# A change to a kernel

A Trainium2 kernel in raw Bass for eight cores. Each change is traced through the code before it is run; then its result is given, and at the end why.

## The inputs

From the reference program:

~~~python
kernel_name = 'mk_macaron_d1_jaxref_1024_54a90f'
def setup_inputs(seed: int = 0):
    np.random.seed(seed)
    _w = jnp.asarray
    def _L0_attn_setup():
        import jax, jax.numpy as jnp
        import numpy as np
        D_IN = 1024
        D_ATT = 1024
        D_OUT = 1024
        N, S = (8, 4096)
        key = jax.random.key(seed)
        ks = jax.random.split(key, 5)
        sc_in = 1.0 / np.sqrt(D_IN)
        sc_att = 1.0 / np.sqrt(D_ATT)
        return {'x': jax.random.normal(ks[0], (N, S, D_IN), dtype=jnp.float32), 'Wq': jax.random.normal(ks[1], (D_IN, D_ATT), dtype=jnp.float32) * sc_in, 'bq': jnp.zeros((D_ATT,), dtype=jnp.float32), 'Wk': jax.random.normal(ks[2], (D_IN, D_ATT), dtype=jnp.float32) * sc_in, 'bk': jnp.zeros((D_ATT,), dtype=jnp.float32), 'Wv': jax.random.normal(ks[3], (D_IN, D_ATT), dtype=jnp.float32) * sc_in, 'bv': jnp.zeros((D_ATT,), dtype=jnp.float32), 'Wo': jax.random.normal(ks[4], (D_ATT, D_OUT), dtype=jnp.float32) * sc_att, 'bo': jnp.zeros((D_OUT,), dtype=jnp.float32)}
    _L0_attn_in = _L0_attn_setup()
    def _L0_ffn_setup():
        import jax, jax.numpy as jnp
        import numpy as np
        D_MODEL = 1024
        key = jax.random.key(seed)
        k_x, k_w, k_a1, k_a2 = jax.random.split(key, 4)
        x = jax.random.normal(k_x, (4, 2048, D_MODEL), dtype=jnp.float32)
        weight = jax.random.normal(k_w, (D_MODEL, D_MODEL), dtype=jnp.float32) * 0.02
        aux_weight1 = jax.random.normal(k_a1, (D_MODEL, D_MODEL), dtype=jnp.float32) * 0.02
        aux_weight2 = jax.random.normal(k_a2, (D_MODEL, D_MODEL), dtype=jnp.float32) * 0.02
        bias = jnp.zeros((D_MODEL,), dtype=jnp.float32)
        return {'x': x, 'weight': weight, 'aux_weight1': aux_weight1, 'aux_weight2': aux_weight2, 'bias': bias}
    _L0_ffn_in = _L0_ffn_setup()
    _d = {
        "L0_attn_x": _L0_attn_in["x"],
        "L0_attn_Wq": _L0_attn_in["Wq"],
        "L0_attn_bq": _L0_attn_in["bq"],
        "L0_attn_Wk": _L0_attn_in["Wk"],
        "L0_attn_bk": _L0_attn_in["bk"],
        "L0_attn_Wv": _L0_attn_in["Wv"],
        "L0_attn_bv": _L0_attn_in["bv"],
        "L0_attn_Wo": _L0_attn_in["Wo"],
        "L0_attn_bo": _L0_attn_in["bo"],
        "L0_ffn_weight": _L0_ffn_in["weight"],
        "L0_ffn_aux_weight1": _L0_ffn_in["aux_weight1"],
        "L0_ffn_aux_weight2": _L0_ffn_in["aux_weight2"],
        "L0_ffn_bias": _L0_ffn_in["bias"],
    }
    _x0 = _d["L0_attn_x"]
    _d["L0_attn_x"] = jax.random.normal(jax.random.fold_in(jax.random.key(seed), 1), (32, 2048, 1024), dtype=_x0.dtype)
    del _x0
    return _d
~~~

## The kernel

This version passes the check below.

~~~python
import numpy as np
import concourse.bass as bass
import concourse.mybir as mybir
from concourse.bass_utils import run_bass_kernel_spmd
F32 = mybir.dt.float32
BF16 = mybir.dt.bfloat16
AF = mybir.ActivationFunctionType
ALU = mybir.AluOpType
AX = mybir.AxisListType
NCORES = 8
SEQ_PER_CORE = 4
S_LEN = 2048
D = 1024
TILE = 512
NT = SEQ_PER_CORE * S_LEN // TILE
NB = 4 * NT
TPS = S_LEN // TILE
NCH = D // 128
def build_program():
    nc = bass.Bass("TRN2", target_bir_lowering=False)
    x_d = nc.dram_tensor("x", [SEQ_PER_CORE * S_LEN, D], F32, kind="ExternalInput").ap()
    wt_d = nc.dram_tensor("Wt", [D, D], F32, kind="ExternalInput").ap()
    a1_d = nc.dram_tensor("A1", [D, D], F32, kind="ExternalInput").ap()
    a2_d = nc.dram_tensor("A2", [D, D], F32, kind="ExternalInput").ap()
    wq_d = nc.dram_tensor("Wq", [D, D], F32, kind="ExternalInput").ap()
    wk_d = nc.dram_tensor("Wk", [D, D], F32, kind="ExternalInput").ap()
    wv_d = nc.dram_tensor("Wv", [D, D], F32, kind="ExternalInput").ap()
    wo_d = nc.dram_tensor("Wo", [D, D], F32, kind="ExternalInput").ap()
    bcol_d = {n: nc.dram_tensor(n, [128, NCH], F32, kind="ExternalInput").ap() for n in ("bq", "bk", "bv")}
    brow_d = {n: nc.dram_tensor(n, [D], F32, kind="ExternalInput").ap() for n in ("bo", "bfn")}
    ibf_d = nc.dram_tensor("Ibf", [128, 128], BF16, kind="ExternalInput").ap()
    out_d = nc.dram_tensor("out", [SEQ_PER_CORE * S_LEN, D], F32, kind="ExternalOutput").ap()
    y1sp = nc.dram_tensor("y1sp", [NT, 128, 4 * D], F32, kind="Internal").ap()
    u2sp = nc.dram_tensor("u2sp", [NT, 128, 4 * D], BF16, kind="Internal").ap()
    def sb(name, cols, dt=F32):
        return nc.alloc_sbuf_tensor(name, [128, cols], dt).ap()
    Mb = sb("Mb", NCH * D, BF16)
    W1 = sb("W1", NCH * D, BF16)
    W2 = sb("W2", NCH * D, BF16)
    W3 = sb("W3", NCH * D, BF16)
    XR = [sb(f"xr{i}", 4 * D) for i in range(3)]
    BF, BO = sb("BF", D), sb("BO", D)
    Tr = [sb(f"tr{i}", D) for i in range(4)]
    U = [sb(f"u{i}", D, BF16) for i in range(4)]
    UF = [sb(f"uf{i}", D, BF16) for i in range(4)]
    U2F = [sb(f"u2f{i}", 4 * D, BF16) for i in range(2)]
    ER = [sb(f"er{i}", TILE) for i in range(4)]
    RR = [sb(f"rr{i}", TILE) for i in range(4)]
    Vb = [sb(f"vb{i}", 4 * D, BF16) for i in range(2)]
    ibf = sb("ibf", 128, BF16)
    bcol = {n: sb(n + "_s", NCH) for n in ("bq", "bk", "bv")}
    KsumP, KVP = sb("KsumP", NCH * NT), sb("KVP", NCH * NT)
    Ksum, KV = sb("Ksum", NCH * SEQ_PER_CORE), sb("KV", NCH * SEQ_PER_CORE)
    bvK = sb("bvK", NCH)
    bst = [sb(f"bst{i}", 12) for i in range(2)]
    mv = {n: [sb(f"mv{n}_{i}", 2) for i in range(4)] for n in (1, 2)}
    rs = {n: [sb(f"rs{n}_{i}", 3) for i in range(4)] for n in (1, 2)}
    nb = [sb(f"nb{i}", 1) for i in range(4)]
    c_mhalf, c_eps6 = sb("c_mhalf", 1), sb("c_eps6", 1)
    Tf = [W2.bitcast(F32)[:, D * i: D * i + D] for i in range(4)]
    PP = [nc.alloc_psum_tensor(f"pp{i}", [128, D], F32).ap() for i in range(3)]
    psT = [nc.alloc_psum_tensor(f"psT{i}", [128, D], BF16).ap() for i in range(2)]
    PB = [PP[i // 2][:, 512 * (i % 2): 512 * (i % 2) + 512] for i in range(6)] + [p.bitcast(F32) for p in psT]
    sem = nc.alloc_semaphore
    s_ibf, s_bcol, s_bf, s_bo = sem("s_ibf"), sem("s_bcol"), sem("s_bf"), sem("s_bo")
    s_w1 = [[sem(f"s_w1_{h}_{c}") for c in range(NCH)] for h in range(2)]
    s_a2 = [sem(f"s_a2_{c}") for c in range(NCH)]
    s_wk, s_wv, s_wq, s_wo = sem("s_wk"), sem("s_wv"), sem("s_wq"), sem("s_wo")
    s_x = [sem(f"s_x{i}") for i in range(3)]
    s_y1st = [sem(f"s_y1st{i}") for i in range(3)]
    s_u2st = [sem(f"s_u2st{i}") for i in range(2)]
    s_y1ld = [sem(f"s_y1ld{i}") for i in range(3)]
    s_u2ld = [sem(f"s_u2ld{i}") for i in range(2)]
    s_out = [sem(f"s_out{i}") for i in range(3)]
    p_pt, p_m, p_t1, p_f1, p_t2, p_k, p_v = (sem(n) for n in ("p_pt", "p_m", "p_t1", "p_f1", "p_t2", "p_k", "p_v"))
    p_q, p_t3, p_o, p_f2 = (sem(n) for n in ("p_q", "p_t3", "p_o", "p_f2"))
    a_nb = sem("a_nb")
    a_pt, a_m, a_t1, a_th1, a_n2, a_t2, a_kr = (sem(n) for n in ("a_pt", "a_m", "a_t1", "a_th1", "a_n2", "a_t2", "a_kr"))
    a_q, a_ln, a_w, a_g, a_th2 = (sem(n) for n in ("a_q", "a_ln", "a_w", "a_g", "a_th2"))
    v_pt, v_m = sem("v_pt"), sem("v_m")
    v_const, v_s1, v_n1, v_b1, v_y1, v_s2, v_kv, v_sum = (
        sem(n) for n in ("v_const", "v_s1", "v_n1", "v_b1", "v_y1", "v_s2", "v_kv", "v_sum"))
    v_qf, v_V, v_t3, v_bo, v_y2, v_s3, v_bf, v_out = (
        sem(n) for n in ("v_qf", "v_V", "v_t3", "v_bo", "v_y2", "v_s3", "v_bf", "v_out"))
    g_r1, g_r2, g_n3 = sem("g_r1"), sem("g_r2"), sem("g_n3")
    def yslot(k):
        return (k + 1) % 3
    HB = [PP[i // 2][:, 512 * (i % 2): 512 * (i % 2) + 512] for i in range(6)]
    QHALF = (5, 1, 0, 4, 2, 0, 1, 0)
    OPAIR = [PP[1], PP[2], PP[1], PP[0]]
    FPAIR = [PP[2], PP[1], PP[2], PP[0]]
    def qbank(k, c):
        return HB[c % 6] if k == 0 else HB[QHALF[c]]
    def U1BUF(b):
        return U[b] if b < 4 else U[b % 2]
    def F1PAIR(b):
        return PP[b % 3] if b < 7 else PP[0]
    def kbank(c):
        return PP[1 + c % 2][:, 0:512]
    def vbank(c):
        return PP[1 + c % 2][:, 512:1024]
    def sync_program(s):
        s.dma_start(out=ibf, in_=ibf_d).then_inc(s_ibf, 16)
        for n in ("bq", "bk", "bv"):
            s.dma_start(out=bcol[n], in_=bcol_d[n]).then_inc(s_bcol, 16)
        def load_x(k):
            s.dma_start(out=XR[k % 3].rearrange("p (sb d) -> p sb d", d=D),
                        in_=x_d[k * TILE:(k + 1) * TILE, :].rearrange("(sb p) d -> p sb d", p=128),
                        ).then_inc(s_x[k % 3], 16)
        for c in range(NCH):
            s.wait_ge(s_w1[0][c], 32)
        load_x(0)
        s.dma_start(out=BF, in_=brow_d["bfn"].partition_broadcast(128)).then_inc(s_bf, 16)
        for c in range(NCH):
            s.wait_ge(s_a2[c], 16)
        load_x(1)
        load_x(2)
        s.dma_start(out=BO, in_=brow_d["bo"].partition_broadcast(128)).then_inc(s_bo, 16)
        for k in range(NT):
            s.wait_ge(v_y1, 4 * (k + 1))
            s.dma_start(out=y1sp[k], in_=XR[k % 3]).then_inc(s_y1st[k % 3], 16)
            s.wait_ge(a_t2, 4 * (k + 1))
            s.dma_start(out=u2sp[k], in_=U2F[k % 2]).then_inc(s_u2st[k % 2], 16)
            if k + 3 < NT:
                s.wait_ge(s_y1st[k % 3], 16 * (k // 3 + 1))
                s.wait_ge(a_n2, 4 * (k + 1))
                load_x(k + 3)
        def load_y1(k):
            s.dma_start(out=XR[yslot(k)], in_=y1sp[k]).then_inc(s_y1ld[yslot(k)], 16)
        def load_u2(k):
            s.dma_start(out=U2F[k % 2], in_=u2sp[k]).then_inc(s_u2ld[k % 2], 16)
        for i in range(3):
            s.wait_ge(s_y1st[i], 16 * ((NT + 2 - i) // 3))
        for i in range(2):
            s.wait_ge(s_u2st[i], 16 * (NT // 2))
        s.wait_ge(a_n2, NB)
        load_y1(0)
        load_y1(1)
        s.wait_ge(p_v, 8 * (NT - 1))
        load_u2(0)
        s.wait_ge(p_v, 8 * NT)
        load_u2(1)
        for k in range(NT + 1):
            if k + 2 < NT:
                s.wait_ge(p_q, 8 * (k + 1))
                load_u2(k + 2)
            if k >= 1:
                for sb_ in range(4):
                    b = 4 * (k - 1) + sb_
                    s.wait_ge(v_out, b + 1)
                    s.dma_start(out=out_d[128 * b:128 * b + 128, :],
                                in_=XR[yslot(k - 1)][:, D * sb_: D * sb_ + D]).then_inc(s_out[yslot(k - 1)], 16)
            if k + 2 < NT:
                if k >= 1:
                    s.wait_ge(s_out[yslot(k - 1)], 64 * ((k - 1) // 3 + 1))
                load_y1(k + 2)
        for i in range(3):
            s.wait_ge(s_out[yslot(i)], 64 * ((NT + 2 - i) // 3))
    def gpsimd_program(g):
        def load_chunk(dst, src, c, done, lo=0, hi=D):
            g.dma_start(out=dst[:, D * c + lo: D * c + hi], in_=src[128 * c: 128 * c + 128, lo:hi]).then_inc(done, 16)
        def load(dst, src, done):
            g.dma_start(out=dst.rearrange("p (c d) -> p c d", d=D),
                        in_=src.rearrange("(c p) d -> p c d", p=128)).then_inc(done, 16)
        for c in range(NCH):
            load_chunk(W2, a1_d, c, s_w1[0][c])
            load_chunk(W1, wt_d, c, s_w1[0][c], 0, 512)
        for c in range(NCH):
            load_chunk(W1, wt_d, c, s_w1[1][c], 512, D)
        for c in range(NCH):
            load_chunk(W3, a2_d, c, s_a2[c])
        g.wait_ge(v_const, 1)
        def rstd_ln1(b):
            r = rs[1][b % 4]
            g.wait_ge(v_s1, b + 1)
            if b >= 4:
                g.wait_ge(v_n1, b - 3)
            g.tensor_tensor(out=r[:, 1:2], in0=r[:, 0:1], in1=c_mhalf, op=ALU.pow).then_inc(g_r1, 1)
        def rstd_ln2(b):
            r = rs[2][b % 4]
            g.wait_ge(v_s2, b + 1)
            if b >= 4:
                g.wait_ge(a_n2, b - 3)
            g.tensor_tensor(out=r[:, 1:2], in0=r[:, 0:1], in1=c_mhalf, op=ALU.pow).then_inc(g_r2, 1)
        def rstd_act(b, ready, freed, done):
            m, r = mv[2][b % 4], rs[2][b % 4]
            g.wait_ge(ready, b + 1)
            if b >= 4:
                g.wait_ge(freed, b - 3)
            g.tensor_scalar(out=r[:, 0:1], in0=m[:, 1:2], scalar1=1e-5, scalar2=None, op0=ALU.add)
            g.drain()
            g.tensor_tensor(out=r[:, 1:2], in0=r[:, 0:1], in1=c_mhalf, op=ALU.pow)
            g.drain()
            g.tensor_scalar(out=r[:, 2:3], in0=m[:, 0:1], scalar1=r[:, 1:2], scalar2=-1.0,
                            op0=ALU.mult, op1=ALU.mult).then_inc(done, 1)
        g.wait_ge(p_pt, 16)
        load(W1, wk_d, s_wk)
        load(W2, wv_d, s_wv)
        for b in range(8):
            rstd_ln1(b)
        g.wait_ge(p_m, 8)
        load(W3, wq_d, s_wq)
        for j in range(-6, NB):
            if 8 <= j + 9 < NB:
                rstd_ln1(j + 9)
            if 0 <= j + 6 < NB:
                rstd_ln2(j + 6)
        g.wait_ge(p_k, 8 * NT)
        load(W1, wo_d, s_wo)
        def norm3(b):
            m, r = mv[2][b % 4], rs[2][b % 4]
            g.wait_ge(v_s3, b + 1)
            g.tensor_scalar(out=r[:, 0:1], in0=m[:, 1:2], scalar1=1e-5, scalar2=None, op0=ALU.add)
            g.tensor_scalar(out=r[:, 2:3], in0=m[:, 0:1], scalar1=-1.0, scalar2=None, op0=ALU.mult)
            g.drain()
            g.tensor_tensor(out=r[:, 1:2], in0=r[:, 0:1], in1=c_mhalf, op=ALU.pow)
            g.drain()
            if b >= 4:
                g.wait_ge(p_t3, b - 3)
            g.tensor_scalar(out=U[b % 4], in0=XR[yslot(b // 4)][:, D * (b % 4): D * (b % 4) + D], scalar1=r[:, 2:3],
                            scalar2=r[:, 1:2], op0=ALU.add, op1=ALU.mult).then_inc(g_n3, 1)
        g.wait_ge(a_n2, NB)
        g.wait_ge(p_t2, NB)
        for b in range(NB):
            norm3(b)
    def tensor_program(t):
        for h in range(2):
            for c in range(NCH):
                t.wait_ge(s_w1[h][c], 32 if h == 0 else 16)
                for m in range(NCH):
                    if h == 1 and c == 0:
                        if m % 2 == 0:
                            t.wait_ge(a_pt, m // 2 + 1)
                        else:
                            t.wait_ge(v_pt, m // 2 + 1)
                    ins = t.matmul(out=PB[m], lhsT=W2[:, D * c + 128 * m: D * c + 128 * m + 128],
                                   rhs=W1[:, D * c + 512 * h: D * c + 512 * h + 512],
                                   start=(c == 0), stop=(c == NCH - 1))
                    if c == NCH - 1:
                        ins.then_inc(p_pt, 1)
        def m_matmul(m, h, c, bank):
            return t.matmul(out=bank, lhsT=Vb[c // 4][:, D * (c % 4) + 128 * m: D * (c % 4) + 128 * m + 128],
                            rhs=W3[:, D * c + 512 * h: D * c + 512 * h + 512],
                            start=(c == 0), stop=(c == NCH - 1))
        for c in range(NCH):
            t.wait_ge(s_a2[c], 16)
            for m in range(4):
                if c == 0:
                    t.wait_ge(a_pt, 5 + m)
                    t.wait_ge(v_pt, 5 + m)
                for h in range(2):
                    ins = m_matmul(m, h, c, PB[2 * m + h])
                if c == NCH - 1:
                    ins.then_inc(p_m, 1)
        def block_matmul(pair, lhs, lcols, rhs):
            for h in range(2):
                for c in range(NCH):
                    ins = t.matmul(out=pair[:, 512 * h: 512 * h + 512], lhsT=lhs[:, lcols(c): lcols(c) + 128],
                                   rhs=rhs[:, D * c + 512 * h: D * c + 512 * h + 512],
                                   start=(c == 0), stop=(c == NCH - 1))
            return ins
        def chunk_matmul(bank, w, c, fm):
            for d in range(NCH):
                ins = t.matmul(out=bank, lhsT=w[:, D * d + 128 * c: D * d + 128 * c + 128],
                               rhs=fm[:, TILE * d: TILE * d + TILE], start=(d == 0), stop=(d == NCH - 1))
            return ins
        def block_transpose(bank, u):
            for c in range(NCH):
                ins = t.transpose(out=bank[:, 128 * c: 128 * c + 128], in_=u[:, 128 * c: 128 * c + 128], identity=ibf)
            return ins
        def ffn1(b):
            if b >= 7:
                t.wait_ge(v_b1, b)
            elif b >= 3:
                t.wait_ge(v_b1, b - 2)
            t.wait_ge(a_t1, b + 1)
            for h in range(2):
                for c in range(NCH):
                    if b == 0 and h == 0 and c == 0:
                        t.wait_ge(v_m, 4)
                    if b == 0 and h == 0:
                        t.wait_ge(a_m, max(c + 1, 5))
                    ins = t.matmul(out=F1PAIR(b)[:, 512 * h: 512 * h + 512],
                                   lhsT=UF[b % 4][:, 128 * c: 128 * c + 128],
                                   rhs=Mb[:, D * c + 512 * h: D * c + 512 * h + 512],
                                   start=(c == 0), stop=(c == NCH - 1))
            ins.then_inc(p_f1, 1)
        def u1_transpose(b):
            t.wait_ge(v_n1, b + 1)
            if b >= 1:
                t.wait_ge(a_t1, b)
            block_transpose(psT[0], U1BUF(b)).then_inc(p_t1, 1)
        def u2_transpose(b):
            t.wait_ge(a_n2, b + 1)
            if b >= 1:
                t.wait_ge(a_t2, b)
            block_transpose(psT[1], U[2 + b % 2]).then_inc(p_t2, 1)
        def k_chunk(k, c):
            if c == 0:
                t.wait_ge(a_t2, 4 * k + 4)
            n = 8 * k + c
            if n >= 2:
                t.wait_ge(a_kr, n - 1)
            else:
                t.wait_ge(v_b1, 5 + n)
            chunk_matmul(kbank(c), W1, c, U2F[k % 2]).then_inc(p_k, 1)
        def v_chunk(k, c):
            n = 8 * k + c
            if n >= 2:
                t.wait_ge(v_kv, n - 1)
            chunk_matmul(vbank(c), W2, c, U2F[k % 2]).then_inc(p_v, 1)
        t.wait_ge(s_ibf, 16)
        for m in range(4, NCH):
            bank = (0, 1, 2, 1)[m - 4]
            if m == 7:
                t.wait_ge(a_m, 6)
            else:
                t.wait_ge(a_m, m - 3)
                t.wait_ge(v_m, m - 3)
            for h in range(2):
                for c in range(NCH):
                    ins = m_matmul(m, h, c, PP[bank][:, 512 * h: 512 * h + 512])
            ins.then_inc(p_m, 1)
            if m == 4:
                t.wait_ge(a_m, 4)
                t.wait_ge(v_m, 4)
            u1_transpose(m - 4)
        for j in range(-6, NB):
            k, q = j // 4, j % 4
            if j == 0:
                t.wait_ge(s_wk, 16)
                t.wait_ge(s_wv, 16)
            if 0 <= j + 6 < NB:
                ffn1(j + 6)
            if 4 <= j + 7 < NB:
                u1_transpose(j + 7)
            if j >= 0:
                k_chunk(k, 2 * q)
                v_chunk(k, 2 * q)
            if 0 <= j + 4 < NB:
                u2_transpose(j + 4)
            if j >= 0:
                k_chunk(k, 2 * q + 1)
                v_chunk(k, 2 * q + 1)
        t.wait_ge(s_wq, 16)
        def q_chunk(k, c):
            if c == 0:
                t.wait_ge(s_u2ld[k % 2], 16 * (k // 2 + 1))
            if k >= 1:
                if c in (0, 3):
                    t.wait_ge(v_bo, 4 * (k - 1) + 2)
                elif c in (1, 2):
                    t.wait_ge(v_bo, 4 * k)
                elif c == 4:
                    t.wait_ge(v_bo, 4 * (k - 1) + 3)
                elif c == 5:
                    t.wait_ge(a_q, 8 * k + 3)
                elif c == 6:
                    t.wait_ge(a_q, 8 * k + 2)
                else:
                    t.wait_ge(a_q, 8 * k + 6)
            elif c < 2:
                t.wait_ge(v_b1, NB)
            elif c == 2:
                t.wait_ge(a_kr, 8 * NT - 1)
            elif c == 3:
                t.wait_ge(v_kv, 8 * NT - 1)
            elif c == 4:
                t.wait_ge(a_kr, 8 * NT)
            elif c == 5:
                t.wait_ge(v_kv, 8 * NT)
            else:
                t.wait_ge(a_q, c - 5)
            chunk_matmul(qbank(k, c), W3, c, U2F[k % 2]).then_inc(p_q, 1)
        def u3_transpose(b):
            t.wait_ge(g_n3, b + 1)
            if b >= 2:
                t.wait_ge(v_t3, b - 1)
            block_transpose(psT[b % 2], U[b % 4]).then_inc(p_t3, 1)
        def o_block(k, q):
            if q == 0:
                if k == 0:
                    t.wait_ge(s_wo, 16)
                    t.wait_ge(a_q, 4)
                else:
                    t.wait_ge(v_bf, 4 * (k - 1) + 2)
            elif q == 1:
                if k == 0:
                    t.wait_ge(a_q, 6)
                else:
                    t.wait_ge(v_bf, 4 * (k - 1) + 3)
            elif q == 2:
                t.wait_ge(v_bo, 4 * k + 1)
            else:
                if k == 0:
                    t.wait_ge(a_q, 8)
                else:
                    t.wait_ge(v_bf, 4 * k)
            for h in range(2):
                for c in range(NCH):
                    if q == 0 and h == 0:
                        t.wait_ge(v_V, 8 * k + c + 1)
                    ins = t.matmul(out=OPAIR[q][:, 512 * h: 512 * h + 512],
                                   lhsT=Vb[k % 2][:, TILE * c + 128 * q: TILE * c + 128 * q + 128],
                                   rhs=W1[:, D * c + 512 * h: D * c + 512 * h + 512],
                                   start=(c == 0), stop=(c == NCH - 1))
            ins.then_inc(p_o, 1)
        def ffn2(k, q):
            b = 4 * k + q
            if q == 0:
                if k + 1 < NT:
                    t.wait_ge(a_q, 8 * (k + 1) + 4)
                else:
                    t.wait_ge(v_bo, 4 * k + 2)
            elif q == 1:
                if k + 1 < NT:
                    t.wait_ge(a_q, 8 * (k + 1) + 5)
                else:
                    t.wait_ge(v_bo, 4 * k + 3)
            elif q == 2:
                t.wait_ge(v_bf, b - 1)
            else:
                if k + 1 < NT:
                    t.wait_ge(a_q, 8 * (k + 1) + 8)
                else:
                    t.wait_ge(v_bo, 4 * k + 4)
            t.wait_ge(v_t3, b + 1)
            block_matmul(FPAIR[q], UF[b % 4], lambda c: 128 * c, Mb).then_inc(p_f2, 1)
        for k in range(NT):
            q_chunk(k, 0)
            q_chunk(k, 1)
            q_chunk(k, 2)
            if k >= 1:
                u3_transpose(4 * (k - 1) + 0)
            q_chunk(k, 3)
            q_chunk(k, 4)
            q_chunk(k, 5)
            if k >= 1:
                ffn2(k - 1, 0)
                u3_transpose(4 * (k - 1) + 1)
            q_chunk(k, 6)
            if k >= 1:
                u3_transpose(4 * (k - 1) + 2)
                ffn2(k - 1, 1)
            q_chunk(k, 7)
            if k >= 1:
                u3_transpose(4 * (k - 1) + 3)
                ffn2(k - 1, 2)
                ffn2(k - 1, 3)
            o_block(k, 0)
            o_block(k, 1)
            o_block(k, 2)
            o_block(k, 3)
        u3_transpose(NB - 4)
        for q in range(1, 4):
            u3_transpose(NB - 4 + q)
            ffn2(NT - 1, q - 1)
        ffn2(NT - 1, 3)
    def scalar_program(a):
        for h in range(2):
            for m in range(0, NCH, 2):
                a.wait_ge(p_pt, 8 * h + m + 1)
                a.activation(out=Vb[m // 4][:, D * (m % 4) + 512 * h: D * (m % 4) + 512 * h + 512], in_=PB[m],
                             func=AF.Copy).then_inc(a_pt, 1)
        def u1_out(b):
            a.wait_ge(p_t1, b + 1)
            if b >= 4:
                a.wait_ge(p_f1, b - 3)
            a.activation(out=UF[b % 4], in_=psT[0], func=AF.Copy).then_inc(a_t1, 1)
        for m in range(4):
            a.wait_ge(p_m, m + 1)
            a.activation(out=Mb[:, D * m: D * m + 512], in_=PB[2 * m], func=AF.Copy).then_inc(a_m, 1)
        for m in range(4, NCH):
            a.wait_ge(p_m, m + 1)
            a.activation(out=Mb[:, D * m: D * m + D], in_=PP[(0, 1, 2, 1)[m - 4]], func=AF.Copy).then_inc(a_m, 1)
            u1_out(m - 4)
        a.wait_ge(s_bcol, 48)
        def tanh1(b):
            a.wait_ge(v_b1, b + 1)
            a.activation(out=Tr[b % 4], in_=Tr[b % 4], func=AF.Tanh).then_inc(a_th1, 1)
        def norm2(b):
            a.wait_ge(g_r2, b + 1)
            if b >= 2:
                a.wait_ge(p_t2, b - 1)
            a.activation(out=nb[b % 4], in_=rs[2][b % 4][:, 2:3], func=AF.Copy,
                         scale=rs[2][b % 4][:, 1:2]).then_inc(a_nb, 1)
            a.wait_ge(a_nb, b + 1)
            a.activation(out=U[2 + b % 2], in_=XR[(b // 4) % 3][:, D * (b % 4): D * (b % 4) + D], func=AF.Identity,
                         bias=nb[b % 4], scale=rs[2][b % 4][:, 1:2]).then_inc(a_n2, 1)
        def u2_out(b):
            k = b // 4
            a.wait_ge(p_t2, b + 1)
            if k >= 2 and b % 4 == 0:
                a.wait_ge(p_v, 8 * (k - 1))
                a.wait_ge(s_u2st[k % 2], 16 * (k // 2))
            fm = U2F[k % 2].rearrange("p (c t) -> p c t", t=TILE)
            a.activation(out=fm[:, :, 128 * (b % 4): 128 * (b % 4) + 128],
                         in_=psT[1].rearrange("p (c t) -> p c t", t=128), func=AF.Copy).then_inc(a_t2, 1)
        def k_out(k, c):
            n = 8 * k + c
            a.wait_ge(p_k, n + 1)
            if n >= 4:
                a.wait_ge(v_kv, n - 3)
            a.activation(out=ER[n % 4], in_=kbank(c), func=AF.Exp, bias=bcol["bk"][:, c:c + 1], scale=1.0)
            a.activation(out=RR[n % 4], in_=kbank(c), func=AF.Relu, bias=bcol["bk"][:, c:c + 1],
                         scale=1.0).then_inc(a_kr, 1)
        for j in range(-7, NB):
            k, q = j // 4, j % 4
            if 0 <= j + 6 < NB:
                tanh1(j + 6)
            if j >= 0:
                k_out(k, 2 * q)
            if 4 <= j + 7 < NB:
                u1_out(j + 7)
            if 0 <= j + 5 < NB:
                norm2(j + 5)
            if 0 <= j + 4 < NB:
                u2_out(j + 4)
            if j >= 0:
                k_out(k, 2 * q + 1)
        a.wait_ge(v_sum, SEQ_PER_CORE)
        def q_out(k, c):
            n = 8 * k + c
            a.wait_ge(p_q, n + 1)
            if n >= 4:
                a.wait_ge(v_V, n - 3)
            else:
                a.wait_ge(v_kv, 8 * NT)
            a.activation(out=ER[n % 4], in_=qbank(k, c), func=AF.Exp, bias=bcol["bq"][:, c:c + 1], scale=1.0)
            a.activation(out=RR[n % 4], in_=qbank(k, c), func=AF.Relu, bias=bcol["bq"][:, c:c + 1],
                         scale=1.0).then_inc(a_q, 1)
        def den_ln(k, c):
            n = 8 * k + c
            i = NCH * (k // TPS) + c
            a.wait_ge(v_qf, n + 1)
            a.activation(out=RR[n % 4], in_=ER[n % 4], func=AF.Ln, bias=c_eps6,
                         scale=Ksum[:, i:i + 1]).then_inc(a_ln, 1)
        def den_inv(k, c):
            n = 8 * k + c
            a.wait_ge(a_ln, n + 1)
            a.activation(out=RR[n % 4], in_=RR[n % 4], func=AF.Exp, scale=-1.0).then_inc(a_w, 1)
        def gelu(k, q):
            b = 4 * k + q
            a.wait_ge(v_bo, b + 1)
            a.activation(out=Tr[b % 4], in_=Tr[b % 4], func=AF.Gelu_apprx_tanh).then_inc(a_g, 1)
        def tanh2(k, q):
            b = 4 * k + q
            a.wait_ge(v_bf, b + 1)
            a.activation(out=Tf[q], in_=Tf[q], func=AF.Tanh).then_inc(a_th2, 1)
        for k in range(NT):
            q_out(k, 0)
            q_out(k, 1)
            q_out(k, 2)
            q_out(k, 3)
            den_ln(k, 0)
            den_ln(k, 1)
            den_inv(k, 0)
            den_inv(k, 1)
            den_ln(k, 2)
            q_out(k, 4)
            den_inv(k, 2)
            den_ln(k, 3)
            q_out(k, 5)
            den_inv(k, 3)
            q_out(k, 6)
            den_ln(k, 4)
            den_ln(k, 5)
            den_inv(k, 4)
            q_out(k, 7)
            den_ln(k, 6)
            den_inv(k, 5)
            den_ln(k, 7)
            den_inv(k, 6)
            den_inv(k, 7)
            if k >= 1:
                tanh2(k - 1, 0)
                tanh2(k - 1, 1)
            gelu(k, 0)
            if k >= 1:
                tanh2(k - 1, 2)
            gelu(k, 1)
            if k >= 1:
                tanh2(k - 1, 3)
            gelu(k, 2)
            gelu(k, 3)
        for q in range(4):
            tanh2(NT - 1, q)
    def vector_program(v):
        v.memset(c_mhalf, -0.5)
        v.memset(c_eps6, 1e-6).then_inc(v_const, 1)
        for h in range(2):
            for m in range(1, NCH, 2):
                v.wait_ge(p_pt, 8 * h + m + 1)
                v.tensor_copy(out=Vb[m // 4][:, D * (m % 4) + 512 * h: D * (m % 4) + 512 * h + 512],
                              in_=PB[m]).then_inc(v_pt, 1)
        def moments(rows, w, m):
            v.bn_stats(out=w[:, 0:6], in_=rows[:, 0:512])
            v.bn_stats(out=w[:, 6:12], in_=rows[:, 512:1024])
            v.drain()
            return v.bn_aggr(out=m, in_=w)
        def xrows(b):
            return XR[(b // 4) % 3][:, D * (b % 4): D * (b % 4) + D]
        def yrows(b):
            return XR[yslot(b // 4)][:, D * (b % 4): D * (b % 4) + D]
        def stats1(b):
            if b % 4 == 0:
                v.wait_ge(s_x[(b // 4) % 3], 16 * (b // 12 + 1))
            v.wait_ge(v_s1, b)
            moments(xrows(b), bst[0], mv[1][b % 4])
            v.drain()
            v.tensor_scalar(out=rs[1][b % 4][:, 0:1], in0=mv[1][b % 4][:, 1:2], scalar1=1e-5, scalar2=None,
                            op0=ALU.add).then_inc(v_s1, 1)
        def norm1(b):
            v.wait_ge(g_r1, b + 1)
            if b >= 6:
                v.wait_ge(p_t1, b - 1)
            elif b >= 4:
                v.wait_ge(p_t1, b - 3)
            v.tensor_scalar(out=U1BUF(b), in0=xrows(b), scalar1=mv[1][b % 4][:, 0:1], scalar2=rs[1][b % 4][:, 1:2],
                            op0=ALU.subtract, op1=ALU.mult).then_inc(v_n1, 1)
        def bias1(b):
            v.wait_ge(p_f1, b + 1)
            v.tensor_tensor(out=Tr[b % 4], in0=F1PAIR(b), in1=BF, op=ALU.add).then_inc(v_b1, 1)
        def resid1(b):
            v.wait_ge(a_th1, b + 1)
            v.scalar_tensor_tensor(out=xrows(b), in0=Tr[b % 4], scalar=0.5, in1=xrows(b),
                                   op0=ALU.mult, op1=ALU.add).then_inc(v_y1, 1)
        def stats2(b):
            if b >= 4:
                v.wait_ge(a_n2, b - 3)
            v.wait_ge(v_y1, b + 1)
            v.wait_ge(v_s2, b)
            moments(xrows(b), bst[1], mv[2][b % 4])
            v.drain()
            v.tensor_scalar(out=rs[2][b % 4][:, 2:3], in0=mv[2][b % 4][:, 0:1], scalar1=-1.0, scalar2=None, op0=ALU.mult)
            v.tensor_scalar(out=rs[2][b % 4][:, 0:1], in0=mv[2][b % 4][:, 1:2], scalar1=1e-5, scalar2=None,
                            op0=ALU.add).then_inc(v_s2, 1)
        def k_feature(k, c):
            n = 8 * k + c
            v.wait_ge(a_kr, n + 1)
            v.scalar_tensor_tensor(out=ER[n % 4], in0=ER[n % 4], scalar=1.0, in1=RR[n % 4],
                                   op0=ALU.min, op1=ALU.add, accum_out=KsumP[:, n:n + 1])
            v.drain()
        def kv_product(k, c):
            n = 8 * k + c
            v.wait_ge(p_v, n + 1)
            v.scalar_tensor_tensor(out=RR[n % 4], in0=vbank(c), scalar=1.0, in1=ER[n % 4],
                                   op0=ALU.mult, op1=ALU.mult, accum_out=KVP[:, n:n + 1]).then_inc(v_kv, 1)
        def sequence_sums(i):
            w = NCH * TPS
            Ks, KVs = Ksum[:, NCH * i: NCH * i + NCH], KV[:, NCH * i: NCH * i + NCH]
            v.drain()
            v.tensor_reduce(out=Ks, in_=KsumP[:, w * i: w * i + w].rearrange("p (t c) -> p c t", c=NCH),
                            axis=AX.X, op=ALU.add)
            v.tensor_reduce(out=KVs, in_=KVP[:, w * i: w * i + w].rearrange("p (t c) -> p c t", c=NCH),
                            axis=AX.X, op=ALU.add)
            v.drain()
            v.tensor_tensor(out=bvK, in0=bcol["bv"], in1=Ks, op=ALU.mult)
            v.drain()
            v.tensor_tensor(out=KVs, in0=KVs, in1=bvK, op=ALU.add).then_inc(v_sum, 1)
        for b in range(4):
            stats1(b)
        for b in range(4):
            norm1(b)
        for m in range(4):
            v.wait_ge(p_m, m + 1)
            v.tensor_copy(out=Mb[:, D * m + 512: D * m + D], in_=PB[2 * m + 1]).then_inc(v_m, 1)
        for b in range(4, 8):
            stats1(b)
        norm1(4)
        norm1(5)
        v.wait_ge(s_bf, 16)
        v.wait_ge(s_bcol, 48)
        bias1(0)
        for b in range(5):
            bias1(b + 1)
            resid1(b)
            stats2(b)
            if b == 3:
                norm1(6)
        norm1(7)
        stats1(8)
        resid1(5)
        stats2(5)
        for j in range(NB):
            k, q = j // 4, j % 4
            if j + 8 < NB:
                norm1(j + 8)
            if j + 6 < NB:
                bias1(j + 6)
            if j + 9 < NB:
                stats1(j + 9)
            if j + 6 < NB:
                resid1(j + 6)
            k_feature(k, 2 * q)
            kv_product(k, 2 * q)
            if j + 6 < NB:
                stats2(j + 6)
            k_feature(k, 2 * q + 1)
            kv_product(k, 2 * q + 1)
            if j % 16 == 15:
                sequence_sums(j // 16)
        v.wait_ge(v_sum, SEQ_PER_CORE)
        v.wait_ge(s_bo, 16)
        def q_feature(k, c):
            n = 8 * k + c
            v.wait_ge(a_q, n + 1)
            v.scalar_tensor_tensor(out=ER[n % 4], in0=ER[n % 4], scalar=1.0, in1=RR[n % 4],
                                   op0=ALU.min, op1=ALU.add).then_inc(v_qf, 1)
        def attend(k, c):
            n = 8 * k + c
            i = NCH * (k // TPS) + c
            v.wait_ge(a_w, n + 1)
            if k >= 2 and c == 0:
                v.wait_ge(p_o, 4 * (k - 1))
            v.scalar_tensor_tensor(out=Vb[k % 2][:, TILE * c: TILE * c + TILE], in0=ER[n % 4], scalar=KV[:, i:i + 1],
                                   in1=RR[n % 4], op0=ALU.mult, op1=ALU.mult).then_inc(v_V, 1)
        def u3_out(b):
            v.wait_ge(p_t3, b + 1)
            if b >= 4:
                v.wait_ge(p_f2, b - 3)
            v.tensor_copy(out=UF[b % 4], in_=psT[b % 2]).then_inc(v_t3, 1)
        def bias_o(k, q):
            b = 4 * k + q
            v.wait_ge(p_o, b + 1)
            v.tensor_tensor(out=Tr[b % 4], in0=OPAIR[q], in1=BO, op=ALU.add).then_inc(v_bo, 1)
        def resid2(k, q):
            b = 4 * k + q
            if q == 0:
                v.wait_ge(s_y1ld[yslot(k)], 16 * (k // 3 + 1))
            v.wait_ge(a_g, b + 1)
            v.tensor_tensor(out=yrows(b), in0=yrows(b), in1=Tr[b % 4], op=ALU.add).then_inc(v_y2, 1)
        def stats3(b):
            if b >= 4:
                v.wait_ge(g_n3, b - 3)
            v.wait_ge(v_y2, b + 1)
            v.wait_ge(v_s3, b)
            moments(yrows(b), bst[b % 2], mv[2][b % 4]).then_inc(v_s3, 1)
        def bias_f(k, q):
            b = 4 * k + q
            v.wait_ge(p_f2, b + 1)
            v.tensor_tensor(out=Tf[q], in0=FPAIR[q], in1=BF, op=ALU.add).then_inc(v_bf, 1)
        def resid3(b):
            v.wait_ge(a_th2, b + 1)
            v.wait_ge(g_n3, b + 1)
            v.scalar_tensor_tensor(out=yrows(b), in0=Tf[b % 4], scalar=0.5, in1=yrows(b),
                                   op0=ALU.mult, op1=ALU.add).then_inc(v_out, 1)
        for k in range(NT):
            q_feature(k, 0)
            q_feature(k, 1)
            q_feature(k, 2)
            if k >= 1:
                stats3(4 * (k - 1) + 3)
            attend(k, 0)
            attend(k, 1)
            q_feature(k, 3)
            if k >= 1:
                u3_out(4 * (k - 1) + 1)
            q_feature(k, 4)
            attend(k, 2)
            if k >= 1:
                u3_out(4 * (k - 1) + 2)
                bias_f(k - 1, 0)
            attend(k, 3)
            q_feature(k, 5)
            if k >= 2:
                resid3(4 * (k - 2) + 2)
            q_feature(k, 6)
            if k >= 2:
                resid3(4 * (k - 2) + 3)
            if k >= 1:
                u3_out(4 * (k - 1) + 3)
            attend(k, 4)
            q_feature(k, 7)
            attend(k, 5)
            if k >= 1:
                bias_f(k - 1, 1)
            attend(k, 6)
            attend(k, 7)
            if k >= 1:
                bias_f(k - 1, 2)
                bias_f(k - 1, 3)
            bias_o(k, 0)
            if k >= 1:
                resid3(4 * (k - 1) + 0)
                resid3(4 * (k - 1) + 1)
            resid2(k, 0)
            bias_o(k, 1)
            stats3(4 * k + 0)
            bias_o(k, 2)
            resid2(k, 1)
            bias_o(k, 3)
            resid2(k, 2)
            stats3(4 * k + 1)
            stats3(4 * k + 2)
            resid2(k, 3)
            u3_out(4 * k + 0)
        resid3(NB - 6)
        resid3(NB - 5)
        stats3(NB - 1)
        u3_out(NB - 3)
        bias_f(NT - 1, 0)
        u3_out(NB - 2)
        u3_out(NB - 1)
        bias_f(NT - 1, 1)
        resid3(NB - 4)
        bias_f(NT - 1, 2)
        resid3(NB - 3)
        bias_f(NT - 1, 3)
        resid3(NB - 2)
        resid3(NB - 1)
    with nc.Block() as block:
        block.sync(sync_program)
        block.gpsimd(gpsimd_program)
        block.tensor(tensor_program)
        block.scalar(scalar_program)
        block.vector(vector_program)
    return nc
def kernel(L0_attn_x, L0_attn_Wq, L0_attn_bq, L0_attn_Wk, L0_attn_bk,
           L0_attn_Wv, L0_attn_bv, L0_attn_Wo, L0_attn_bo,
           L0_ffn_weight, L0_ffn_aux_weight1, L0_ffn_aux_weight2, L0_ffn_bias):
    import ml_dtypes
    x = np.ascontiguousarray(np.asarray(L0_attn_x, dtype=np.float32))
    Wq = np.ascontiguousarray(np.asarray(L0_attn_Wq, np.float32))
    Wk = np.ascontiguousarray(np.asarray(L0_attn_Wk, np.float32))
    Wv = np.ascontiguousarray(np.asarray(L0_attn_Wv, np.float32))
    Wo = np.ascontiguousarray(np.asarray(L0_attn_Wo, np.float32))
    W = np.asarray(L0_ffn_weight, np.float32)
    A1 = np.ascontiguousarray(np.asarray(L0_ffn_aux_weight1, np.float32))
    A2 = np.ascontiguousarray(np.asarray(L0_ffn_aux_weight2, np.float32))
    Wt = np.ascontiguousarray(W.T)
    def bias_fm(b):
        return np.ascontiguousarray(np.asarray(b, np.float32).reshape(NCH, 128).T)
    def bias_row(b):
        return np.ascontiguousarray(np.asarray(b, np.float32))
    identbf = np.eye(128, dtype=np.float32).astype(ml_dtypes.bfloat16)
    nc = build_program()
    in_maps = []
    for ci in range(NCORES):
        xs = x[ci * SEQ_PER_CORE:(ci + 1) * SEQ_PER_CORE].reshape(SEQ_PER_CORE * S_LEN, D)
        in_maps.append({
            "x": np.ascontiguousarray(xs),
            "Wt": Wt, "A1": A1, "A2": A2,
            "Wq": Wq, "Wk": Wk, "Wv": Wv, "Wo": Wo,
            "bq": bias_fm(L0_attn_bq), "bk": bias_fm(L0_attn_bk), "bv": bias_fm(L0_attn_bv),
            "bo": bias_row(L0_attn_bo), "bfn": bias_row(L0_ffn_bias),
            "Ibf": identbf,
        })
    res = run_bass_kernel_spmd(nc, in_maps, core_ids=list(range(NCORES)))
    out = np.concatenate([r["out"].reshape(SEQ_PER_CORE, S_LEN, D)
                          for r in res.results], axis=0)
    return out
~~~

## The check

Each version is built for the chip and then run in the instruction-level simulator with its race detector on. The run must end, and the outputs must be finite and agree with the reference within bounds. A version can fail by a data race, a semaphore race, a deadlock, NaN or inf, wrong values, a read of memory that it has not written, or a refusal by the build. The simulator fills memory that was never written with NaN and refuses most reads of bytes that still belong to an earlier tile.

## Change 1, to the kernel above

~~~diff
--- before.py
+++ after.py
@@ -46,7 +46,7 @@
     U2F = [sb(f"u2f{i}", 4 * D, BF16) for i in range(2)]
     ER = [sb(f"er{i}", TILE) for i in range(4)]
     RR = [sb(f"rr{i}", TILE) for i in range(4)]
-    Vb = [sb(f"vb{i}", 4 * D, BF16) for i in range(2)]
+    W4 = sb("W4", NCH * D, BF16)
     ibf = sb("ibf", 128, BF16)
     bcol = {n: sb(n + "_s", NCH) for n in ("bq", "bk", "bv")}
     KsumP, KVP = sb("KsumP", NCH * NT), sb("KVP", NCH * NT)
@@ -57,6 +57,7 @@
     rs = {n: [sb(f"rs{n}_{i}", 3) for i in range(4)] for n in (1, 2)}
     nb = [sb(f"nb{i}", 1) for i in range(4)]
     c_mhalf, c_eps6 = sb("c_mhalf", 1), sb("c_eps6", 1)
+    Ab = [W1[:, 4 * D * i: 4 * D * i + 4 * D] for i in range(2)]
     Tf = [W2.bitcast(F32)[:, D * i: D * i + D] for i in range(4)]
     PP = [nc.alloc_psum_tensor(f"pp{i}", [128, D], F32).ap() for i in range(3)]
     psT = [nc.alloc_psum_tensor(f"psT{i}", [128, D], BF16).ap() for i in range(2)]
@@ -200,13 +201,12 @@
             rstd_ln1(b)
         g.wait_ge(p_m, 8)
         load(W3, wq_d, s_wq)
+        load(W4, wo_d, s_wo)
         for j in range(-6, NB):
             if 8 <= j + 9 < NB:
                 rstd_ln1(j + 9)
             if 0 <= j + 6 < NB:
                 rstd_ln2(j + 6)
-        g.wait_ge(p_k, 8 * NT)
-        load(W1, wo_d, s_wo)
         def norm3(b):
             m, r = mv[2][b % 4], rs[2][b % 4]
             g.wait_ge(v_s3, b + 1)
@@ -239,7 +239,7 @@
                     if c == NCH - 1:
                         ins.then_inc(p_pt, 1)
         def m_matmul(m, h, c, bank):
-            return t.matmul(out=bank, lhsT=Vb[c // 4][:, D * (c % 4) + 128 * m: D * (c % 4) + 128 * m + 128],
+            return t.matmul(out=bank, lhsT=W4[:, D * c + 128 * m: D * c + 128 * m + 128],
                             rhs=W3[:, D * c + 512 * h: D * c + 512 * h + 512],
                             start=(c == 0), stop=(c == NCH - 1))
         for c in range(NCH):
@@ -401,8 +401,8 @@
                     if q == 0 and h == 0:
                         t.wait_ge(v_V, 8 * k + c + 1)
                     ins = t.matmul(out=OPAIR[q][:, 512 * h: 512 * h + 512],
-                                   lhsT=Vb[k % 2][:, TILE * c + 128 * q: TILE * c + 128 * q + 128],
-                                   rhs=W1[:, D * c + 512 * h: D * c + 512 * h + 512],
+                                   lhsT=Ab[k % 2][:, TILE * c + 128 * q: TILE * c + 128 * q + 128],
+                                   rhs=W4[:, D * c + 512 * h: D * c + 512 * h + 512],
                                    start=(c == 0), stop=(c == NCH - 1))
             ins.then_inc(p_o, 1)
         def ffn2(k, q):
@@ -460,7 +460,7 @@
         for h in range(2):
             for m in range(0, NCH, 2):
                 a.wait_ge(p_pt, 8 * h + m + 1)
-                a.activation(out=Vb[m // 4][:, D * (m % 4) + 512 * h: D * (m % 4) + 512 * h + 512], in_=PB[m],
+                a.activation(out=W4[:, D * m + 512 * h: D * m + 512 * h + 512], in_=PB[m],
                              func=AF.Copy).then_inc(a_pt, 1)
         def u1_out(b):
             a.wait_ge(p_t1, b + 1)
@@ -575,12 +575,18 @@
             if k >= 1:
                 tanh2(k - 1, 0)
                 tanh2(k - 1, 1)
-            gelu(k, 0)
-            if k >= 1:
+            if k + 1 == NT:
                 tanh2(k - 1, 2)
-            gelu(k, 1)
-            if k >= 1:
                 tanh2(k - 1, 3)
+                gelu(k, 0)
+                gelu(k, 1)
+            else:
+                gelu(k, 0)
+                if k >= 1:
+                    tanh2(k - 1, 2)
+                gelu(k, 1)
+                if k >= 1:
+                    tanh2(k - 1, 3)
             gelu(k, 2)
             gelu(k, 3)
         for q in range(4):
@@ -591,7 +597,7 @@
         for h in range(2):
             for m in range(1, NCH, 2):
                 v.wait_ge(p_pt, 8 * h + m + 1)
-                v.tensor_copy(out=Vb[m // 4][:, D * (m % 4) + 512 * h: D * (m % 4) + 512 * h + 512],
+                v.tensor_copy(out=W4[:, D * m + 512 * h: D * m + 512 * h + 512],
                               in_=PB[m]).then_inc(v_pt, 1)
         def moments(rows, w, m):
             v.bn_stats(out=w[:, 0:6], in_=rows[:, 0:512])
@@ -713,7 +719,7 @@
             v.wait_ge(a_w, n + 1)
             if k >= 2 and c == 0:
                 v.wait_ge(p_o, 4 * (k - 1))
-            v.scalar_tensor_tensor(out=Vb[k % 2][:, TILE * c: TILE * c + TILE], in0=ER[n % 4], scalar=KV[:, i:i + 1],
+            v.scalar_tensor_tensor(out=Ab[k % 2][:, TILE * c: TILE * c + TILE], in0=ER[n % 4], scalar=KV[:, i:i + 1],
                                    in1=RR[n % 4], op0=ALU.mult, op1=ALU.mult).then_inc(v_V, 1)
         def u3_out(b):
             v.wait_ge(p_t3, b + 1)
@@ -739,6 +745,8 @@
         def bias_f(k, q):
             b = 4 * k + q
             v.wait_ge(p_f2, b + 1)
+            if k >= 1:
+                v.wait_ge(v_out, b - 3)
             v.tensor_tensor(out=Tf[q], in0=FPAIR[q], in1=BF, op=ALU.add).then_inc(v_bf, 1)
         def resid3(b):
             v.wait_ge(a_th2, b + 1)
@@ -780,6 +788,8 @@
             if k >= 1:
                 bias_f(k - 1, 2)
                 bias_f(k - 1, 3)
+            if k + 1 == NT:
+                break
             bias_o(k, 0)
             if k >= 1:
                 resid3(4 * (k - 1) + 0)
@@ -795,18 +805,31 @@
             stats3(4 * k + 2)
             resid2(k, 3)
             u3_out(4 * k + 0)
-        resid3(NB - 6)
-        resid3(NB - 5)
+        last = NT - 1
+        bias_o(last, 0)
+        resid3(NB - 8)
+        resid2(last, 0)
+        stats3(NB - 4)
+        bias_o(last, 1)
+        resid2(last, 1)
+        stats3(NB - 3)
+        bias_o(last, 2)
+        u3_out(NB - 4)
+        resid2(last, 2)
+        stats3(NB - 2)
+        bias_o(last, 3)
+        u3_out(NB - 3)
+        resid2(last, 3)
         stats3(NB - 1)
-        u3_out(NB - 3)
-        bias_f(NT - 1, 0)
+        bias_f(last, 0)
         u3_out(NB - 2)
+        resid3(NB - 7)
+        bias_f(last, 1)
         u3_out(NB - 1)
-        bias_f(NT - 1, 1)
-        resid3(NB - 4)
-        bias_f(NT - 1, 2)
-        resid3(NB - 3)
-        bias_f(NT - 1, 3)
+        for b in range(NB - 6, NB - 2):
+            resid3(b)
+        bias_f(last, 2)
+        bias_f(last, 3)
         resid3(NB - 2)
         resid3(NB - 1)
     with nc.Block() as block:
~~~

### Trace

1. The hunks, in order.
- `Vb` (two 4·D bf16 buffers) becomes `W4` (8·D bf16). Both are 16 KiB per partition, so space is unchanged.
- `Ab` names the two halves of `W1`.
- gpsimd: the Wo load goes to `W4`, right after the Wq load; the wait `p_k, 8 * NT` and the late load into `W1` leave.
- PE: `m_matmul` reads `W4`; `o_block` reads lhsT from `Ab` and rhs from `W4`.
- ACT and DVE evacuations of P write `W4`; `attend` writes `Ab`.
- ACT: in the last trip `tanh2(k-1,2)` and `tanh2(k-1,3)` go before the gelus.
- DVE: `bias_f` waits on `v_out`; the last trip breaks early and a new tail follows.

2. Indices. The old `Vb[m // 4]` at `D * (m % 4)` is `W4` at `D * m`; m = 7, h = 1 ends at 8192, the width. `m_matmul` with c = 7, m = 7 ends at 8192 also. `Ab[1]` is `W1[:, 4096:8192]`; its last slice, c = 7, is 3584:4096. `Ab` is bf16, as `Vb` was. Every operand stays legal.

3. Can the Wo DMA overwrite `W4` while it is still needed? Writers are the 16 evacuations, and `m_matmul` is the only reader of P. gpsimd executes `g.wait_ge(p_m, 8)` before both loads. The eighth `p_m` increment is on the last matmul of m = 7, and the Trainium skill states that matmuls complete in program order. Thus all reads are done, and the evacuation writes were awaited by PE (`a_pt`, `v_pt` up to 8) before them. The first reader of Wo, `o_block(0,0)`, executes `t.wait_ge(s_wo, 16)`. `s_wo` has this one increment only. Closed.

4. Does `attend` overwrite Wk in `W1` too early? `attend(0,0)` waits `a_w >= 1`, which follows `a_ln`, `v_qf`, `a_q` and `p_q >= 1`. On PE every `k_chunk` precedes `q_chunk(0,0)`. DVE has also passed `a_kr >= 256·8/16 = 128` at its last `k_feature` (NT = 16, 8·NT = 128), and ACT had waited `p_k >= 128` for that. Hence all Wk reads are over for both halves, and the Wk DMA was awaited through `s_wk`. No later instruction reads `W1` as a weight, since `o_block` now takes `W4`.

5. Reuse of `Ab`. `attend(2,0)` waits `p_o >= 4`, so the four o_blocks of k = 0 are done; `attend(15,0)` waits 56, which covers o_blocks of k = 13. `o_block` waits `v_V >= 8k+c+1` for each c in q = 0. The ping-pong is that of the old buffer.

6. The gpsimd wait `p_k` that left also guarded what follows it. What does `norm3(0)` still need? It writes `U[0]` and `rs[2][0]`. `U[0]` and `U[1]` were last read by `u1_transpose` of b = 62 and 63, at j = 55 and 56 on PE. The wait `p_t2 >= NB` (64) is met at j = 59, `u2_transpose(63)`, which is later on PE. `U[2]`, `U[3]` were last read by those u2 transposes. `rs[2]` readers are `norm2` and `rstd_ln2`, covered by `a_n2 >= 64`. `v_s3 >= 1` orders it after the `norm1` writes. The removed wait is not missed.

7. `bias_f`: the new wait is on DVE's own semaphore, so the increment must have been issued before it. In trip k it handles b = 4(k-1)+q and needs `resid3(b-4)`, that is 4(k-2)+q.
- Trip k = 1: b < 4, no wait.
- Trip k = 2: b = 4 needs `v_out >= 1`; `resid3(0)` and `resid3(1)` ran in trip 1. b = 5 needs 2. b = 6 and 7 need 3 and 4; `resid3(2)`, `resid3(3)` ran earlier in trip 2.
- Trip k = 15: b = 56..59 need 53..56; `resid3(52)`, `(53)` ran in trip 14, `(54)`, `(55)` in trip 15 before. `v_out` is 56 at the break.

8. The tail, by numbers (NB = 64, last = 15). `resid3` issue order is 56, 57, then 58, 59, 60, 61, then 62, 63: ascending and complete, so the sync engine's `v_out >= b+1` still means block b. `bias_f(15,0)`, b = 60, needs 57: met after `resid3(56)`. b = 61 needs 58: `resid3(57)` stands before it. b = 62, 63 need 59, 60: the loop brings 62. No self-deadlock there.

9. Is every DVE wait in the tail reachable?
- `bias_o(15,0)`: `o_block(15,0)` needs `v_bf >= 58` and `v_V`; all issued before the break.
- `resid3(56)`: `a_th2 >= 57`, `tanh2(14,0)` needs `v_bf >= 57`. Good.
- `resid2(15,0)`: `a_g >= 61`. ACT now runs `tanh2(14,2)` and `(14,3)` first, needing `v_bf` 59 and 60, both before the break. `ffn2(14,3)` needs `a_q >= 128`, `q_out(15,7)`, earlier on ACT.
- `stats3(60)`: `g_n3 >= 57`, `v_s3 >= 60`; `stats3(59)` ran in trip 15.
- `bias_o(15,1)`, `resid2(15,1)`: `o_block(15,1)` needs `v_bf >= 59`; gelu(1) needs `v_bo >= 62`. Good.
- `bias_o(15,2)`: `o_block(15,2)` needs `v_bo >= 61`.
- `u3_out(60)`: PE must pass `o_block(15,3)` (needs `v_bf >= 60`) and `u3_transpose(60)`, which needs `g_n3 >= 61`, from `stats3(60)`, and `v_t3 >= 59`. `u3_out(56..59)` are all issued before the break.

10. Rest of the tail against PE, whose order is T60, T61, F60, T62, F61, T63, F62, F63.
- `u3_out(61)`: T61 needs `g_n3 >= 62`, from `stats3(61)`, issued; `v_t3 >= 60`.
- `bias_f` 60: F60 needs `v_bo >= 62` and `v_t3 >= 61`, both issued.
- `u3_out(62)`: T62 needs `g_n3 >= 63` (`stats3(62)`) and `v_t3 >= 61`.
- `bias_f` 61: F61 needs `v_bo >= 63` and `v_t3 >= 62`.
- `u3_out(63)`: T63 needs `g_n3 >= 64`, `v_t3 >= 62`; `stats3(63)` is issued.
- `resid3(60)`, `(61)`: `a_th2` 61, 62 follow `v_bf` 61, 62, issued.
- `bias_f` 62, 63: F62 needs `v_bf >= 61`, `v_t3 >= 63`; F63 needs `v_bo >= 64`, `v_t3 >= 64`. All reachable.

11. PSUM and buffer reuse under the new order. F60 writes PP[2] after `v_bo >= 62` released OPAIR[1]; F61 writes PP[1] after `v_bo >= 63`; F62 reuses PP[2] after `v_bf >= 61`; F63 takes PP[0] after `v_bo >= 64`. `u3_out` keeps `p_f2 >= b-3` for `UF` and T(b) keeps `v_t3 >= b-1` for `psT`. `Tr[0]` written by `bias_o(15,0)` was last read by `resid2(14,0)`, which stands on DVE before `bias_f(14,1)`, whose `v_bf` 58 `o_block(15,0)` waits for ahead of the `p_o >= 61` that `bias_o(15,0)` waits for; `resid2` reads after `a_g`. `Tf[q]` is rewritten only after `v_out` shows its `resid3` reader complete, which the new wait makes explicit. `XR` rows written by `resid3(57..59)` had `norm3` done through `g_n3`.

12. Sync. Later `resid3(57..59)` delays only stores: the last `load_y1(15)` is issued in sync's trip 13, after `v_out >= 52`, reached in DVE trip 14 by `resid3(51)`. No cycle with `resid2(15,0)`.

13. Weighing: the riskiest new access is `attend` writing over Wk in `W1`; `a.wait_ge(p_k, n + 1)` followed by DVE's `v.wait_ge(a_kr, n + 1)` in `k_feature` closes it. The tail has all work once, each wait met by an earlier issue. Nothing numeric changes. The forecast is a pass.

Verdict before the run: it passes the check (chance of passing: 93 in 100).

### Result

The version passed the check. It also gave the right result on a Trainium2 chip.

## Why change 1 passed

A near version failed with a data race:

~~~text
RaceCondition: Single-core race (core 0)
WRITE(W2) without proper synchronization with prior op READ(W2) which is DVE instruction #1812, but this WRITE is only synchronized with DVE instructions through #1808.
Prior Instruction I-17119 : DVE TensorScalarPtr out=[dt.float32@xr0_set+1024:[[4096, 128], [1, 1024]]] in=[dt.float32@W2_set+1024:[[4096, 128], [1, 1024]], 0.5, dt.float32@xr0_set+1024:[[4096, 128], [1, 1024]]] op0=AluOpType.mult reverse0=False op1=AluOpType.add reverse1=False apply_transpose=False is_tensor_scalar_addr=False is_scalar_tensor_tensor=True is_tensor_tensor_scan=False negate_second_output=False  update:S[v_out]++1
[cut]
~~~

From that version to this one:

~~~diff
--- before.py
+++ after.py
@@ -746,4 +746,6 @@
             b = 4 * k + q
             v.wait_ge(p_f2, b + 1)
+            if k >= 1:
+                v.wait_ge(v_out, b - 3)
             v.tensor_tensor(out=Tf[q], in0=FPAIR[q], in1=BF, op=ALU.add).then_inc(v_bf, 1)
         def resid3(b):
~~~

The risk lies in the new DVE tail. `Tf` has four slots, so block 61 rewrites `Tf[1]`, which `resid3` of block 57 reads. The tail issues `resid3(NB - 7)` directly before `bias_f(last, 1)`. The older wait, `v.wait_ge(p_f2, b + 1)`, reaches back only through PE: `ffn2` of block 61 waits `v_t3 >= 62`, met by `u3_out(61)`, which precedes that `resid3`. The last drain before that `resid3` is the one inside `stats3(NB - 1)`, so it does not cover the read either. Program order on DVE is not accepted as an order here. The added `v.wait_ge(v_out, b - 3)` asks for `v_out >= 58`, the increment of block 57's read.

The near version differs by that wait alone. Its message names a read of `W2_set+1024` with `xr0_set+1024` as output and `update:S[v_out]`: a `resid3` with slot 1 and `yslot` 0. Block 57 fits, since k = 14 gives yslot 0. The numbers fit too: leaving out waits and drains, the Vector program has 1,822 instructions, `resid3` of block 57 is #1812, and the drain in `stats3(NB - 1)` comes right after #1808. The writer is not printed, but the next instruction that writes `Tf[1]` is `bias_f(last, 1)`, and the one line that cures the race stands in `bias_f`. Blocks 62 and 63 rewrite `Tf[2]` and `Tf[3]` with no drain after the `resid3` of blocks 58 and 59, and the same wait covers them.

In the starting kernel `resid3` of block 57 stood inside the last trip, before `u3_out(NB - 3)`, so `v_t3 >= 62` covered it. The message shows the rule: a DVE overwrite must be ordered after an earlier DVE read by a semaphore path or a drain, not by queue order alone.

The `W1`/`W4` exchange holds by `g.wait_ge(p_m, 8)` and the `p_k`, `a_kr` chain.

The trace in hindsight. The forecast was right. Steps 7, 8 and 11 decided it: they count the `v_out` thresholds, find each met by an earlier `resid3`, and tie the wait to reuse of `Tf[q]`. Step 13 ranks the `attend` write over Wk as riskiest; that access is closed as it says, but the tail's `Tf` reuse, reported at `Tf[1]`, was the narrow place, where one line separates a race from a pass. Step 11 calls the order made "explicit" without showing that the `p_f2` path fails to cover block 57. The result settles the open question of deadlock in the tail and of the early Wo load into `W4`.

To carry over. When a reordered tail moves a buffer's last read next to the instruction that overwrites it on the same Vector queue, recount which earlier instruction the existing cross-engine wait reaches, and, where it does not reach the reader, check that a wait that covers the reader, such as one on its own increment, or an explicit drain stands before the write.
